# A change to a kernel

A Trainium2 kernel in raw Bass. Each change is traced through the code before it is run; then its result is given, and at the end why.

## The inputs

From the reference program:

~~~python
kernel_name = 'mk_perceiver_d1_seqx_r8_3b9205'
~~~

The reference program's inputs, by name, type and shape:

~~~text
x: float32 [32, 64, 512]
ctx_4096: float32 [32, 128, 512]
L0_xattn_Wq_d: float32 [512, 64]
L0_xattn_W_qk: float32 [64, 512]
L0_xattn_Wkv_d: float32 [512, 32]
L0_xattn_Wv_u: float32 [32, 512]
L0_attn_Wqkv: float32 [512, 384]
L0_attn_bqkv: float32 [384]
L0_attn_Wo: float32 [128, 512]
L0_attn_bo: float32 [512]
L0_ffn_weight: float32 [512, 512]
L0_ffn_hadamard: float32 [512, 512]
~~~

## The kernel

This version passes the check below.

~~~python
from contextlib import ExitStack
import numpy as np
import concourse.bass as bass
from concourse import mybir
F32 = mybir.dt.float32
BF16 = mybir.dt.bfloat16
ALU = mybir.AluOpType
ACT = mybir.ActivationFunctionType
AX = mybir.AxisListType
P = 128
B, SQ, SKV, E = 32, 64, 128, 512
PAIRS = B // 2
EC = E // P
NH, LAT = 16, 32
LQ = E // 8
D2 = E // 4
EPS = 1e-5
ROUND = 1.5 * 2.0 ** 23
QMAX, QMIN, FLOOR = 7.0, -8.0, 1e-5
def perceiver_kernel(nc, x_rows, x_cols, ctx_cols, wq_d, w_qk, wkv_d, wv_u, wqkv, bqkv, wo, bo, weight, hadamard, out):
    with ExitStack() as ctx:
        def sb(name, shape, dt=F32):
            return ctx.enter_context(nc.sbuf_tensor(name, shape, dt))
        def sem(name):
            return ctx.enter_context(nc.semaphore(name))
        wq_raw = sb("wq_raw", [P, EC, LQ])
        wq_c = sb("wq_c", [P, EC, LQ])
        wkv_s = sb("wkv_s", [P, EC, LAT])
        wqk2 = sb("wqk2", [P, E])
        wv_bd = sb("wv_bd", [P, EC, P])
        wqkv_s = sb("wqkv_s", [P, EC, 3 * D2])
        b_qkv = sb("b_qkv", [P, 3])
        wo_s = sb("wo_s", [P, E])
        bo_row = sb("bo_row", [P, E])
        bv_wide = sb("bv_wide", [P, P])
        const_row = sb("const_row", [P, E])
        had_s = sb("had_s", [P, EC, E])
        w_rows = sb("w_rows", [P, EC, E])
        w_neg = sb("w_neg", [P, E])
        tern = sb("tern", [P, EC, E], BF16)
        tern_t = sb("tern_t", [P, EC, E], BF16)
        w_abs = sb("w_abs", [P, EC])
        w_scale = sb("w_scale", [P, EC])
        w_half = sb("w_half", [P, EC])
        w_nhalf = sb("w_nhalf", [P, EC])
        w_wide = sb("w_wide", [P, EC, P])
        scale_row = sb("scale_row", [P, E])
        ident = sb("ident", [P, P])
        ident_b = sb("ident_b", [P, P], BF16)
        fold = sb("fold", [P, LAT])
        fold4 = sb("fold4", [P, 4, LAT])
        mean_w = sb("mean_w", [P, P])
        power = sb("power", [P, 1])
        score_scale = sb("score_scale", [P, 1])
        xt = sb("xt", [P, 2, EC, P])
        ct = sb("ct", [P, 2, EC, 2 * SKV])
        xr = sb("xr", [P, 2, E])
        stat1 = sb("stat1", [P, 6])
        mv1 = sb("mv1", [P, 2])
        var1 = sb("var1", [P, 1])
        rstd1 = sb("rstd1", [P, 1])
        rstd1_d = sb("rstd1_d", [P, 2])
        cq = sb("cq", [P, P])
        ckv_p = sb("ckv_p", [P, 2 * SKV])
        ckv_t = sb("ckv_t", [P, 2, SKV])
        q_t = sb("q_t", [P, 2, EC, SQ])
        ckv_n = sb("ckv_n", [P, 2, 2, LAT])
        mx = sb("mx", [P, 2, 8])
        prob = sb("prob", [P, 2, 8, SKV])
        prob_t = sb("prob_t", [P, 2, 8, P])
        sum_a = sb("sum_a", [P, 2, 8])
        rsum = sb("rsum", [P, EC, 4])
        u_t = sb("u_t", [P, EC, P])
        xm = sb("xm", [P, NH, LAT])
        x2 = sb("x2", [P, E])
        stat2 = sb("stat2", [P, 6])
        mv2 = sb("mv2", [P, 2])
        aux2 = sb("aux2", [P, 2])
        rstd2 = sb("rstd2", [P, 1])
        x2n = sb("x2n", [P, E])
        x2b = sb("x2b", [P, E])
        x2t = sb("x2t", [P, EC, P])
        q2 = sb("q2", [P, P])
        k2 = sb("k2", [P, P])
        v2 = sb("v2", [P, P])
        mx2 = sb("mx2", [P, 1])
        s2s = sb("s2s", [P, SQ])
        p2 = sb("p2", [P, P])
        sum2 = sb("sum2", [P, 1])
        rsum2 = sb("rsum2", [P, 1])
        p2t = sb("p2t", [P, P])
        o2t = sb("o2t", [P, P])
        x3 = sb("x3", [P, 2, E])
        stat3 = sb("stat3", [P, 6])
        mv3 = sb("mv3", [P, 2])
        aux3 = sb("aux3", [P, 2])
        rstd3 = sb("rstd3", [P, 1])
        x3n = sb("x3n", [P, E])
        x3t = sb("x3t", [P, EC, P])
        amax = sb("amax", [P, 1])
        qscale = sb("qscale", [P, 1])
        qinv = sb("qinv", [P, 1])
        z = sb("z", [P, E])
        qi = sb("qi", [P, E], BF16)
        qi_t = sb("qi_t", [P, EC, P], BF16)
        prod = sb("prod", [P, E])
        res = sb("res", [P, 2, E])
        ps = ctx.enter_context(nc.psum_tensor("ps", [P, 8, 512], F32))
        W0, W1, W2, W3 = 4, 5, 6, 7
        qit_bank = ps[:, W3, :].bitcast(BF16)[:, 0:E]
        ld_w = {k: sem("ld_" + k) for k in ("wq", "wkv", "wqk", "wv", "wqkv", "b", "wo", "w", "had")}
        ld_xt = [sem(f"ld_xt{i}") for i in range(2)]
        ld_ct = [sem(f"ld_ct{i}") for i in range(2)]
        ld_xr = [sem(f"ld_xr{i}") for i in range(2)]
        res_free = [sem(f"res_free{i}") for i in range(2)]
        (consts_set, ident_set, zero_wv, mean_made, wq_ready, wabs_done, wscale_done, whalf_done, neg_done,
         tern_done, ternt_made, ternt_read, fold_made, wide_done, row_made, row_read, cb_made, const_ready, bvw_done) = [sem(n) for n in (
            "consts_set", "ident_set", "zero_wv", "mean_made", "wq_ready", "wabs_done", "wscale_done", "whalf_done",
            "neg_done", "tern_done", "ternt_made", "ternt_read", "fold_made", "wide_done", "row_made", "row_read", "cb_made",
            "const_ready", "bvw_done")]
        names = ("cq", "ckvp", "ckvt", "qt", "ckvn", "s", "u", "xo", "x2t", "qkv", "s2", "p2t", "o2t", "wo", "x3t",
                 "had", "qit", "int")
        made = {k: sem("made_" + k) for k in names}
        read = {k: sem("read_" + k) for k in names}
        pt_made, pt_read = sem("pt_made"), [sem("pt_read_act"), sem("pt_read_dve")]
        done = {k: sem("done_" + k) for k in (
            "stat1", "mv1", "var1", "rstd1", "rstd1d", "mx", "exp", "rsum", "xm", "stat2", "mv2", "aux2", "rstd2", "x2n",
            "x2b", "mx2", "s2s", "exp2", "rsum2", "stat3", "mv3", "aux3", "rstd3", "x3n", "amax", "qscale", "qinv", "z",
            "qi", "res")}
        def after(eng, s, pair, per=1):
            if isinstance(pair, int) and pair < 0:
                return
            eng.wait_ge(s, (pair + 1) * per)
        def pipeline(eng, body):
            body(0, 0, 0, True, False, False, False)
            body(1, 0, 1, True, True, False, False)
            body(2, 1, 0, True, True, True, False)
            body(3, 1, 1, True, True, True, True)
            with eng.Fori(2, PAIRS // 2) as j:
                body(j * 2, j, 0, True, True, True, True)
                body(j * 2 + 1, j, 1, True, True, True, True)
            body(PAIRS, PAIRS // 2, 0, False, True, True, True)
            body(PAIRS + 1, PAIRS // 2, 1, False, False, True, True)
            body(PAIRS + 2, PAIRS // 2 + 1, 0, False, False, False, True)
        def pt_copy(eng, copy, a, g):
            eng.wait_ge(pt_made, a * 4 + g + 1)
            after(eng, made["u"], a - 1)
            return copy(prob_t[:, g // 2, 4 * (g % 2):4 * (g % 2) + 4, :],
                        ps[:, g, :].rearrange("p (i t) -> p i t", i=4))
        block = ctx.enter_context(nc.Block())
        @block.sync
        def _(sp):
            def load(pair, par):
                after(sp, made["cq"], pair - 2)
                sp.dma_start(xt[:, par], x_cols[bass.ds(pair, 1)].rearrange("o p c t -> (o p) c t")).then_inc(ld_xt[par], 16)
                after(sp, made["ckvp"], pair - 2)
                sp.dma_start(ct[:, par], ctx_cols[bass.ds(pair, 1)].rearrange("o p c t -> (o p) c t")).then_inc(ld_ct[par], 16)
                after(sp, read["xo"], pair - 2)
                sp.dma_start(xr[:, par], x_rows[bass.ds(pair, 1)].rearrange("o p e -> (o p) e")).then_inc(ld_xr[par], 16)
            def store(pair, par):
                after(sp, done["res"], pair)
                sp.dma_start(out[bass.ds(pair, 1)].rearrange("o p e -> (o p) e"), res[:, par]).then_inc(res_free[par], 16)
            sp.dma_start(wq_raw[:], wq_d.rearrange("(c p) n -> p c n", p=P)).then_inc(ld_w["wq"], 16)
            sp.dma_start(wkv_s[:], wkv_d.rearrange("(c p) n -> p c n", p=P)).then_inc(ld_w["wkv"], 16)
            load(0, 0)
            for r in range(2):
                sp.dma_start(wqk2[64 * r:64 * r + 64, :], w_qk).then_inc(ld_w["wqk"], 16)
            sp.dma_start(w_rows[:], weight.rearrange("(c p) n -> p c n", p=P)).then_inc(ld_w["w"], 16)
            load(1, 1)
            sp.wait_ge(zero_wv, 1)
            for r in range(4):
                sp.dma_start(wv_bd[32 * r:32 * r + 32, :, 32 * r:32 * r + 32],
                             wv_u.rearrange("l (c r d) -> l c r d", c=EC, r=4)[:, :, r, :]).then_inc(ld_w["wv"], 16)
            for s in range(3):
                sp.dma_start(b_qkv[:, s:s + 1], bqkv.rearrange("(s p o) -> s p o", p=P, o=1)[s]).then_inc(ld_w["b"], 16)
            sp.dma_start(bo_row[:], bo.rearrange("(o n) -> o n", o=1).to_broadcast([P, E])).then_inc(ld_w["b"], 16)
            sp.dma_start(wo_s[:], wo).then_inc(ld_w["wo"], 16)
            sp.dma_start(wqkv_s[:], wqkv.rearrange("(c p) n -> p c n", p=P)).then_inc(ld_w["wqkv"], 16)
            sp.dma_start(had_s[:], hadamard.rearrange("(c p) n -> p c n", p=P)).then_inc(ld_w["had"], 16)
            load(2, 0)
            load(3, 1)
            with sp.Fori(2, PAIRS // 2) as j:
                load(j * 2, 0)
                store(j * 2 - 4, 0)
                load(j * 2 + 1, 1)
                store(j * 2 - 3, 1)
            for p in range(PAIRS - 4, PAIRS):
                store(p, p % 2)
            for par in range(2):
                sp.wait_ge(res_free[par], 16 * (1 + PAIRS // 2))
        @block.gpsimd
        def _(pool):
            nc.gpsimd.memset(mean_w[:], 1.0 / E).then_inc(consts_set, 1)
            nc.gpsimd.memset(power[:], -0.5).then_inc(consts_set, 1)
            nc.gpsimd.memset(score_scale[:], float(LAT) ** -0.5).then_inc(consts_set, 1)
            nc.gpsimd.memset(ident[:], 0.0).then_inc(ident_set, 1)
            nc.gpsimd.memset(ident_b[:], 0.0).then_inc(ident_set, 1)
            nc.gpsimd.memset(p2[:], 0.0).then_inc(consts_set, 1)
            pool.wait_ge(ident_set, 2)
            for m in (ident, ident_b):
                nc.gpsimd.affine_select(out=m[:], in_=m[:], compare_op=ALU.not_equal, fill=1.0, base=0,
                                        pattern=[[-1, P]], channel_multiplier=1).then_inc(ident_set, 1)
            nc.gpsimd.memset(wv_bd[:], 0.0).then_inc(zero_wv, 1)
            pool.wait_ge(consts_set, 4)
            for par in range(2):
                nc.gpsimd.memset(res[:, par, 0:1], 0.0).then_inc(res_free[par], 16)
            def body(n, k, par, has_n, has_n1, has_n2, has_n3):
                n1, n2, n3 = n - 1, n - 2, n - 3
                if has_n2:
                    after(pool, done["aux3"], n2)
                    after(pool, made["x3t"], n2 - 1)
                    nc.gpsimd.tensor_tensor(rstd3[:], aux3[:, 0:1], power[:], ALU.pow).then_inc(done["rstd3"], 1)
                    pool.wait_ge(consts_set, 4)
                    after(pool, done["rstd3"], n2)
                    nc.gpsimd.tensor_scalar(x3n[:], x3[:, par], aux3[:, 1:2], rstd3[:], ALU.add, ALU.mult)\
                        .then_inc(done["x3n"], 1)
                if has_n:
                    after(pool, done["var1"], n)
                    after(pool, done["rstd1d"], n - 1)
                    nc.gpsimd.tensor_tensor(rstd1[:], var1[:], power[:], ALU.pow).then_inc(done["rstd1"], 1)
                    after(pool, done["rstd1"], n)
                    after(pool, done["exp"], n - 1, 2)
                    for bb in range(2):
                        for half in range(2):
                            rows = slice(64 * bb, 64 * bb + 64)
                            last = nc.gpsimd.tensor_tensor(rstd1_d[64 * half:64 * half + 64, bb:bb + 1],
                                                           rstd1[rows, :], score_scale[rows, :], ALU.mult)
                    last.then_inc(done["rstd1d"], 1)
                    after(pool, done["rstd1d"], n)
                if has_n3:
                    after(pool, read["int"], n3)
                    pool.wait_ge(res_free[1 - par], (k - 1 if par == 0 else k) * 16)
                    nc.gpsimd.tensor_tensor(res[:, 1 - par], prod[:], x3[:, 1 - par], ALU.add).then_inc(done["res"], 1)
                if has_n1:
                    after(pool, done["aux2"], n1)
                    after(pool, made["x2t"], n1 - 1)
                    nc.gpsimd.tensor_tensor(rstd2[:], aux2[:, 0:1], power[:], ALU.pow).then_inc(done["rstd2"], 1)
                    pool.wait_ge(consts_set, 4)
                    after(pool, done["rstd2"], n1)
                    nc.gpsimd.tensor_scalar(x2n[:], x2[:], aux2[:, 1:2], rstd2[:], ALU.add, ALU.mult)\
                        .then_inc(done["x2n"], 1)
                    if isinstance(n1, int) and n1 == 0:
                        pool.wait_ge(const_ready, 1)
                    after(pool, read["wo"], n1 - 1)
                    nc.gpsimd.tensor_tensor(x2b[:], x2[:], const_row[:], ALU.add).then_inc(done["x2b"], 1)
            pipeline(pool, body)
        @block.scalar
        def _(act):
            def copy(dst, src):
                return nc.scalar.activation(dst, src, ACT.Copy)
            def exp_a(n, bb):
                act.wait_ge(read["s"], n * 2 + 1 + bb)
                for i in range(8):
                    last = nc.scalar.activation(prob[:, bb, i], prob[:, bb, i], ACT.Exp, scale=rstd1_d[:, bb:bb + 1],
                                                accum_out=sum_a[:, bb, i:i + 1])
                last.then_inc(done["exp"], 1)
            def body(n, k, par, has_n, has_n1, has_n2, has_n3):
                n1, n2 = n - 1, n - 2
                if has_n:
                    after(act, made["cq"], n)
                    after(act, made["qt"], n - 1)
                    copy(cq[:], ps[:, W2, 0:P]).then_inc(read["cq"], 1)
                if has_n1:
                    pt_copy(act, copy, n1, 0).then_inc(pt_read[0], 1)
                if has_n2:
                    after(act, done["s2s"], n2)
                    after(act, made["p2t"], n2 - 1)
                    after(act, done["rsum2"], n2 - 1)
                    for bb in range(2):
                        h = slice(64 * bb, 64 * bb + 64)
                        last = nc.scalar.activation(p2[h, h], s2s[h, :], ACT.Exp, scale=float(D2) ** -0.5,
                                                    accum_out=sum2[h, :])
                        last.then_inc(done["exp2"], 1)
                if has_n:
                    after(act, made["ckvp"], n)
                    after(act, made["ckvt"], n - 1)
                    copy(ckv_p[:], ps[:, W0, 0:2 * SKV]).then_inc(read["ckvp"], 1)
                if has_n1:
                    pt_copy(act, copy, n1, 2).then_inc(pt_read[0], 1)
                if has_n2:
                    after(act, made["p2t"], n2)
                    after(act, made["o2t"], n2 - 1)
                    copy(p2t[:], ps[:, W1, 0:P]).then_inc(read["p2t"], 1)
                if has_n:
                    after(act, made["ckvt"], n)
                    after(act, made["s"], n - 1, 2)
                    copy(ckv_t[:], ps[:, W0, 0:2 * SKV].rearrange("p (b k) -> p b k", b=2)).then_inc(read["ckvt"], 1)
                    after(act, made["qt"], n)
                    copy(q_t[:], ps[:, W2, :].rearrange("p (c b q) -> p b c q", c=EC, b=2)).then_inc(read["qt"], 1)
                if has_n2:
                    after(act, made["o2t"], n2)
                    after(act, made["wo"], n2 - 1)
                    copy(o2t[:], ps[:, W1, 0:P]).then_inc(read["o2t"], 1)
                if has_n:
                    act.wait_ge(ld_w["b"], 64)
                    after(act, made["ckvn"], n)
                    after(act, made["u"], n - 2)
                    copy(ckv_n[:, par], ps[:, W0, 0:2 * LAT].rearrange("p (b l) -> p b l", b=2))\
                        .then_inc(read["ckvn"], 1)
                if has_n1:
                    after(act, made["u"], n1)
                    after(act, made["xo"], n1 - 1)
                    copy(u_t[:], ps[:, W0, :].rearrange("p (c t) -> p c t", c=EC)).then_inc(read["u"], 1)
                if has_n2:
                    after(act, made["x3t"], n2)
                    after(act, made["had"], n2 - 1)
                    copy(x3t[:], ps[:, W1, :].rearrange("p (c t) -> p c t", c=EC)).then_inc(read["x3t"], 1)
                if has_n1:
                    after(act, made["x2t"], n1)
                    after(act, made["qkv"], n1 - 1)
                    copy(x2t[:], ps[:, W2, :].rearrange("p (c t) -> p c t", c=EC)).then_inc(read["x2t"], 1)
                if has_n:
                    after(act, done["rstd1d"], n)
                    after(act, done["rsum"], n1)
                    exp_a(n, 0)
                if has_n1:
                    after(act, made["qkv"], n1)
                    after(act, made["s2"], n1 - 1)
                    after(act, made["o2t"], n1 - 1)
                    nc.scalar.activation(q2[:], ps[:, W0, 0:P], ACT.Identity, bias=b_qkv[:, 0:1])
                    nc.scalar.activation(k2[:], ps[:, W0, P:2 * P], ACT.Identity, bias=b_qkv[:, 1:2])
                    copy(v2[:], ps[:, W0, 2 * P:3 * P]).then_inc(read["qkv"], 1)
                if has_n:
                    exp_a(n, 1)
            pipeline(act, body)
        @block.vector
        def _(dve):
            V = nc.vector
            dve.wait_ge(mean_made, 1)
            V.tensor_tensor(wq_c[:], wq_raw[:], ps[:, W0, 0:LQ].unsqueeze(1).to_broadcast([P, EC, LQ]),
                            ALU.subtract).then_inc(wq_ready, 1)
            dve.wait_ge(ident_set, 4)
            V.tensor_reduce(fold[:], ident[:].rearrange("p (r l) -> p l r", r=4), AX.X, ALU.add).then_inc(fold_made, 1)
            dve.wait_ge(fold_made, 1)
            V.tensor_copy(fold4[:], fold[:].unsqueeze(1).to_broadcast([P, 4, LAT])).then_inc(fold_made, 1)
            def ternary_scales():
                dve.wait_ge(ld_w["w"], 16)
                V.tensor_reduce(w_abs[:], w_rows[:], AX.X, ALU.add, apply_absolute_value=True).then_inc(wabs_done, 1)
                dve.wait_ge(wabs_done, 1)
                V.tensor_scalar(w_scale[:], w_abs[:], 1.0 / E, FLOOR, ALU.mult, ALU.max).then_inc(wscale_done, 1)
                dve.wait_ge(wscale_done, 1)
                V.tensor_scalar(w_half[:], w_scale[:], 0.5, None, ALU.mult)
                V.tensor_scalar(w_nhalf[:], w_scale[:], -0.5, None, ALU.mult).then_inc(whalf_done, 1)
                V.tensor_copy(w_wide[:], w_scale[:].unsqueeze(2).to_broadcast([P, EC, P])).then_inc(wide_done, 1)
            def ternary_weights():
                dve.wait_ge(whalf_done, 1)
                for c in range(EC):
                    if c:
                        dve.wait_ge(tern_done, c)
                    V.tensor_scalar(w_neg[:], w_rows[:, c, :], w_nhalf[:, c:c + 1], None, ALU.is_lt)\
                        .then_inc(neg_done, 1)
                    dve.wait_ge(neg_done, c + 1)
                    V.scalar_tensor_tensor(tern[:, c, :], w_rows[:, c, :], w_half[:, c:c + 1], w_neg[:], ALU.is_gt,
                                           ALU.subtract).then_inc(tern_done, 1)
            def set_tern_t(half):
                dve.wait_ge(ternt_made, half + 1)
                V.tensor_copy(tern_t[:, 2 * half:2 * half + 2, :],
                              ps[:, W1 if half == 0 else W3, :].bitcast(BF16).rearrange("p (c o) -> p c o", c=2))\
                    .then_inc(ternt_read, 1)
            def stats(src, stat, mv, aux, key, pair):
                V.bn_stats(stat[:], src).then_inc(done["stat" + key], 1)
                dve.wait_ge(ld_w["w"], 16)
                after(dve, done["stat" + key], pair)
                V.bn_aggr(mv[:], stat[:]).then_inc(done["mv" + key], 1)
                after(dve, done["mv" + key], pair)
                after(dve, done["x" + key + "n"], pair - 1)
                V.tensor_scalar(aux[:, 1:2], mv[:, 0:1], -1.0, None, ALU.mult)
                V.tensor_scalar(aux[:, 0:1], mv[:, 1:2], EPS, None, ALU.add).then_inc(done["aux" + key], 1)
            def body(n, k, par, has_n, has_n1, has_n2, has_n3):
                n1, n2, n3 = n - 1, n - 2, n - 3
                if has_n3:
                    after(dve, made["had"], n3)
                    V.tensor_reduce(amax[:], ps[:, W3, :], AX.X, ALU.max, apply_absolute_value=True)\
                        .then_inc(done["amax"], 1)
                    after(dve, done["amax"], n3)
                    after(dve, read["int"], n3 - 1)
                    V.tensor_scalar(qscale[:], amax[:], FLOOR, 1.0 / QMAX, ALU.max, ALU.mult)\
                        .then_inc(done["qscale"], 1)
                    after(dve, done["qscale"], n3)
                    V.reciprocal(qinv[:], qscale[:]).then_inc(done["qinv"], 1)
                    after(dve, done["qinv"], n3)
                    V.tensor_scalar(z[:], ps[:, W3, :], qinv[:], ROUND, ALU.mult, ALU.add).then_inc(read["had"], 1)
                    after(dve, read["had"], n3)
                    after(dve, made["qit"], n3 - 1)
                    V.tensor_scalar(qi[:], z[:], ROUND, QMAX, ALU.subtract, ALU.min).then_inc(done["qi"], 1)
                if has_n2:
                    after(dve, made["s2"], n2)
                    V.tensor_reduce(mx2[:], ps[:, W1, 0:SQ], AX.X, ALU.max).then_inc(done["mx2"], 1)
                    after(dve, done["mx2"], n2)
                    after(dve, done["exp2"], n2 - 1, 2)
                    V.tensor_scalar(s2s[:], ps[:, W1, 0:SQ], mx2[:], None, ALU.subtract).then_inc(done["s2s"], 1)
                if has_n1:
                    pt_copy(dve, V.tensor_copy, n1, 1).then_inc(pt_read[1], 1)
                if has_n3:
                    after(dve, made["qit"], n3)
                    after(dve, made["int"], n3 - 1)
                    V.tensor_scalar(qi_t[:], qit_bank.rearrange("p (c t) -> p c t", c=EC), QMIN, None, ALU.max)\
                        .then_inc(read["qit"], 1)
                if has_n1:
                    pt_copy(dve, V.tensor_copy, n1, 3).then_inc(pt_read[1], 1)
                    after(dve, done["exp"], n1, 2)
                    after(dve, done["xm"], n1 - 1)
                    for bb in range(2):
                        for half in range(2):
                            last = V.reciprocal(
                                rsum[64 * bb:64 * bb + 64, half::2, :],
                                sum_a[64 * half:64 * half + 64, bb, :].rearrange("p (r c) -> p c r", r=4))
                    last.then_inc(done["rsum"], 1)
                if has_n2:
                    after(dve, done["exp2"], n2, 2)
                    after(dve, read["wo"], n2 - 1)
                    V.reciprocal(rsum2[:], sum2[:]).then_inc(done["rsum2"], 1)
                    after(dve, made["wo"], n2)
                    after(dve, done["rsum2"], n2)
                    after(dve, done["x2b"], n2)
                    after(dve, done["res"], n2 - 2)
                    V.scalar_tensor_tensor(x3[:, par], ps[:, W1, :], rsum2[:], x2b[:], ALU.mult, ALU.add)\
                        .then_inc(read["wo"], 1)
                if has_n2:
                    after(dve, read["wo"], n2)
                    stats(x3[:, par], stat3, mv3, aux3, "3", n2)
                if has_n:
                    after(dve, made["cq"], n)
                    dve.wait_ge(ld_xr[par], (k + 1) * 16)
                    V.bn_stats(stat1[:], xr[:, par]).then_inc(done["stat1"], 1)
                    dve.wait_ge(ld_w["wq"], 16)
                    after(dve, done["stat1"], n)
                    V.bn_aggr(mv1[:], stat1[:]).then_inc(done["mv1"], 1)
                    after(dve, done["mv1"], n)
                    after(dve, done["rstd1"], n - 1)
                    V.tensor_scalar(var1[:], mv1[:, 1:2], EPS, None, ALU.add).then_inc(done["var1"], 1)
                if has_n3:
                    after(dve, made["int"], n3)
                    after(dve, done["res"], n3 - 1)
                    V.scalar_tensor_tensor(prod[:], ps[:, W3, :], qscale[:], scale_row[:], ALU.mult, ALU.mult)\
                        .then_inc(read["int"], 1)
                if has_n1:
                    after(dve, made["xo"], n1)
                    after(dve, done["x2b"], n1 - 1)
                    V.tensor_tensor(xm[:], ps[:, W2, :].rearrange("p (h d) -> p h d", h=NH),
                                    rsum[:].rearrange("p c (r o) -> p (c r) o", o=1).to_broadcast([P, NH, LAT]), ALU.mult)\
                        .then_inc(done["xm"], 1)
                    after(dve, done["xm"], n1)
                    V.tensor_tensor(x2[:], xm[:].rearrange("p h d -> p (h d)"), xr[:, 1 - par], ALU.add)\
                        .then_inc(read["xo"], 1)
                    after(dve, read["xo"], n1)
                    stats(x2[:], stat2, mv2, aux2, "2", n1)
                if isinstance(n, int) and n == 1:
                    dve.wait_ge(cb_made, 1)
                    V.tensor_tensor(const_row[:], ps[:, W3, :], bo_row[:], ALU.add).then_inc(const_ready, 1)
                    set_tern_t(0)
                def less_max(bb):
                    s_b = ps[:, 0:4, 256 * bb:256 * bb + 256].rearrange("p r (h k) -> p r h k", h=2)
                    V.tensor_reduce(mx[:, bb].rearrange("p (r h) -> p r h", r=4), s_b, AX.X, ALU.max)\
                        .then_inc(done["mx"], 1)
                    if bb == 0:
                        after(dve, pt_made, n - 1, 4)
                    dve.wait_ge(done["mx"], n * 2 + 1 + bb)
                    V.tensor_tensor(prob[:, bb].rearrange("p (r h) k -> p r h k", r=4), s_b,
                                    mx[:, bb].rearrange("p (r h o) -> p r h o", r=4, o=1)
                                    .to_broadcast([P, 4, 2, SKV]), ALU.subtract).then_inc(read["s"], 1)
                if isinstance(n, int) and n == 0:
                    ternary_scales()
                if has_n:
                    after(dve, made["s"], n, 2)
                    less_max(0)
                    less_max(1)
                if isinstance(n, int) and n == 0:
                    ternary_weights()
                    dve.wait_ge(ld_w["b"], 64)
                    V.tensor_copy(bv_wide[:], b_qkv[:, 2:3].to_broadcast([P, P])).then_inc(bvw_done, 1)
                if isinstance(n, int) and n == 1:
                    set_tern_t(1)
                    dve.wait_ge(row_made, 1)
                    V.tensor_copy(scale_row[:], ps[:, W1, :]).then_inc(row_read, 1)
            pipeline(dve, body)
        @block.tensor
        def _(pe):
            pe.wait_ge(consts_set, 4)
            pe.wait_ge(ld_w["wq"], 16)
            for c in range(EC):
                mm = pe.matmul(ps[:, W0, 0:LQ], mean_w[:], wq_raw[:, c, :], start=(c == 0), stop=(c == EC - 1))
            mm.then_inc(mean_made, 1)
            pe.wait_ge(ident_set, 4)
            pe.wait_ge(wq_ready, 1)
            for key, count in (("wkv", 1), ("wqk", 2)):
                pe.wait_ge(ld_w[key], 16 * count)
            pe.wait_ge(fold_made, 2)
            def ternary_transposed(half):
                pe.wait_ge(tern_done, EC)
                bank = ps[:, W1 if half == 0 else W3, :].bitcast(BF16)
                for c in range(2):
                    for o in range(EC):
                        mm = pe.transpose(bank[:, (EC * c + o) * P:(EC * c + o + 1) * P],
                                          tern[:, o, (2 * half + c) * P:(2 * half + c + 1) * P], ident_b[:])
                mm.then_inc(ternt_made, 1)
            def wide_rows_first():
                pe.wait_ge(bvw_done, 1)
                pe.wait_ge(ld_w["wo"], 16)
                pe.matmul(ps[:, W3, :], bv_wide[:], wo_s[:], start=True, stop=True).then_inc(cb_made, 1)
                ternary_transposed(0)
            def wide_rows_second():
                pe.wait_ge(const_ready, 1)
                ternary_transposed(1)
                pe.wait_ge(wide_done, 1)
                pe.wait_ge(ternt_read, 1)
                for o in range(EC):
                    mm = pe.matmul(ps[:, W1, o * P:(o + 1) * P], w_wide[:, o, :], ident[:], start=True, stop=True)
                mm.then_inc(row_made, 1)
            def body(n, k, par, has_n, has_n1, has_n2, has_n3):
                n1, n2, n3 = n - 1, n - 2, n - 3
                def scores(bb, h):
                    for r in range(4):
                        g = slice(32 * r, 32 * r + 32)
                        mm = pe.matmul(ps[:, r, 256 * bb + P * h:256 * bb + P * h + P],
                                       q_t[g, bb, 2 * h:2 * h + 2, :].rearrange("p c q -> p (c q)"),
                                       ckv_t[g, bb, :], start=True, stop=True)
                    if h:
                        mm.then_inc(made["s"], 1)
                def had(ch):
                    mm = pe.matmul(ps[:, W3, :], x3t[:, ch, :], had_s[:, ch, :], start=(ch == 0), stop=(ch == EC - 1))
                    if ch == EC - 1:
                        mm.then_inc(made["had"], 1)
                def weighted(bb):
                    for r in range(4):
                        mm = pe.matmul(ps[32 * r:32 * r + 32, W0, :].rearrange("p (c t) -> p c t", c=EC)
                                       [:, :, 64 * bb:64 * bb + 64],
                                       ckv_n[:, 1 - par, bb, :],
                                       prob_t[:, bb, 2 * r:2 * r + 2, :].rearrange("p i (h q) -> p (i h) q", h=2),
                                       start=True, stop=True)
                    if bb:
                        mm.then_inc(made["u"], 1)
                def integers(ch):
                    mm = pe.matmul(ps[:, W3, :], qi_t[:, ch, :], tern_t[:, ch, :], start=(ch == 0), stop=(ch == EC - 1))
                    if ch == EC - 1:
                        mm.then_inc(made["int"], 1)
                def transposed(g):
                    if g % 2 == 0:
                        pe.wait_ge(done["exp"], n1 * 2 + g // 2 + 1)
                    for i in range(4):
                        mm = pe.transpose(ps[:, g, i * P:(i + 1) * P], prob[:, g // 2, 4 * (g % 2) + i, :], ident[:])
                    mm.then_inc(pt_made, 1)
                if has_n:
                    pe.wait_ge(ld_xt[par], (k + 1) * 16)
                    after(pe, read["x2t"], n2)
                    if isinstance(n, int) and n == 1:
                        after(pe, read["qt"], n1)
                    for i in range(2):
                        for t in range(2):
                            ch = 2 * t + i
                            mm = pe.matmul(ps[64 * t:64 * t + 64, W2, 0:P], wq_c[:, ch, :], xt[:, par, ch, :],
                                           start=(i == 0), stop=(i == 1))
                    mm.then_inc(made["cq"], 1)
                if has_n1:
                    after(pe, read["s"], n1, 2)
                    transposed(0)
                    transposed(1)
                if has_n2:
                    after(pe, read["qkv"], n2)
                    after(pe, read["x3t"], n3)
                    if isinstance(n, int) and n == 2:
                        pe.wait_ge(row_read, 1)
                    for bb in range(2):
                        h = slice(64 * bb, 64 * bb + 64)
                        mm = pe.matmul(ps[h, W1, 0:SQ], q2[:, h], k2[:, h], start=True, stop=True)
                    mm.then_inc(made["s2"], 1)
                if has_n:
                    pe.wait_ge(ld_ct[par], (k + 1) * 16)
                    after(pe, read["qkv"], n2)
                    if isinstance(n, int) and n == 1:
                        after(pe, read["ckvn"], n1)
                    for ch in range(EC):
                        mm = pe.matmul(ps[32 * ch:32 * ch + 32, W0, 0:2 * SKV], wkv_s[:, ch, :], ct[:, par, ch, :],
                                       start=True, stop=True)
                    mm.then_inc(made["ckvp"], 1)
                if has_n1:
                    transposed(2)
                    transposed(3)
                if has_n3:
                    after(pe, done["qi"], n3)
                    for ch in range(EC):
                        mm = pe.transpose(qit_bank[:, ch * P:(ch + 1) * P], qi[:, ch * P:(ch + 1) * P], ident_b[:])
                    mm.then_inc(made["qit"], 1)
                if has_n:
                    after(pe, read["cq"], n)
                    for ch in range(EC):
                        mm = pe.matmul(ps[:, W2, ch * P:(ch + 1) * P], wqk2[:, ch * P:(ch + 1) * P], cq[:],
                                       start=True, stop=True)
                    mm.then_inc(made["qt"], 1)
                if has_n2:
                    after(pe, done["exp2"], n2, 2)
                    pe.transpose(ps[:, W1, 0:P], p2[:], ident[:]).then_inc(made["p2t"], 1)
                if has_n:
                    after(pe, read["ckvp"], n)
                    pe.matmul(ps[:, W0, 0:2 * SKV], fold4[:].rearrange("p r l -> p (r l)"), ckv_p[:], start=True,
                              stop=True).then_inc(made["ckvt"], 1)
                if has_n3:
                    after(pe, read["qit"], n3)
                    integers(0)
                    integers(1)
                if has_n2:
                    after(pe, read["p2t"], n2)
                    pe.matmul(ps[:, W1, 0:P], v2[:], p2t[:], start=True, stop=True).then_inc(made["o2t"], 1)
                if has_n3:
                    integers(2)
                    integers(3)
                if has_n:
                    pe.wait_ge(ident_set, 4)
                    after(pe, read["ckvt"], n)
                    for bb in range(2):
                        mm = pe.transpose(ps[:, W0, bb * LAT:(bb + 1) * LAT], ckv_t[0:LAT, bb, :], ident[0:LAT, 0:LAT])
                    mm.then_inc(made["ckvn"], 1)
                if has_n2:
                    after(pe, read["o2t"], n2)
                    pe.matmul(ps[:, W1, :], o2t[:], wo_s[:], start=True, stop=True).then_inc(made["wo"], 1)
                if has_n1:
                    after(pe, read["ckvn"], n if has_n else n1)
                    for bb in range(2):
                        for i in range(2):
                            pe.wait_ge(pt_read[i], n1 * 2 + bb + 1)
                        weighted(bb)
                if has_n:
                    after(pe, read["qt"], n)
                    for i in range(2):
                        after(pe, pt_read[i], n1, 2)
                    scores(0, 0)
                if has_n1:
                    after(pe, read["u"], n1)
                    if has_n:
                        after(pe, read["qt"], n)
                    if isinstance(n, int) and n == 1:
                        pe.wait_ge(ld_w["wv"], 64)
                    for ch in range(EC):
                        mm = pe.matmul(ps[:, W2, ch * P:(ch + 1) * P], u_t[:, ch, :], wv_bd[:, ch, :], start=True,
                                       stop=True)
                    mm.then_inc(made["xo"], 1)
                if has_n:
                    scores(0, 1)
                    scores(1, 0)
                if isinstance(n, int) and n == 1:
                    wide_rows_first()
                if has_n2:
                    after(pe, done["x3n"], n2)
                    after(pe, read["wo"], n2)
                    for ch in range(EC):
                        mm = pe.transpose(ps[:, W1, ch * P:(ch + 1) * P], x3n[:, ch * P:(ch + 1) * P], ident[:])
                    mm.then_inc(made["x3t"], 1)
                if has_n:
                    scores(1, 1)
                if has_n2:
                    after(pe, read["x3t"], n2)
                    after(pe, read["int"], n3)
                    if isinstance(n, int) and n == 2:
                        pe.wait_ge(ternt_read, 2)
                        pe.wait_ge(ld_w["had"], 16)
                    had(0)
                    had(1)
                if has_n1:
                    after(pe, done["x2n"], n1)
                    after(pe, read["xo"], n1)
                    for ch in range(EC):
                        mm = pe.transpose(ps[:, W2, ch * P:(ch + 1) * P], x2n[:, ch * P:(ch + 1) * P], ident[:])
                    mm.then_inc(made["x2t"], 1)
                if isinstance(n, int) and n == 1:
                    wide_rows_second()
                if has_n2:
                    had(2)
                    had(3)
                if has_n1:
                    after(pe, read["x2t"], n1)
                    after(pe, read["u"], n1)
                    if isinstance(n, int) and n == 1:
                        pe.wait_ge(ld_w["wqkv"], 16)
                    for s in range(3):
                        for ch in range(EC):
                            w, xc = wqkv_s[:, ch, s * P:(s + 1) * P], x2t[:, ch, :]
                            mm = pe.matmul(ps[:, W0, s * P:(s + 1) * P], w if s < 2 else xc, xc if s < 2 else w,
                                           start=(ch == 0), stop=(ch == EC - 1))
                    mm.then_inc(made["qkv"], 1)
            pipeline(pe, body)
def kernel(x, ctx_4096, L0_xattn_Wq_d, L0_xattn_W_qk, L0_xattn_Wkv_d, L0_xattn_Wv_u, L0_attn_Wqkv, L0_attn_bqkv,
           L0_attn_Wo, L0_attn_bo, L0_ffn_weight, L0_ffn_hadamard):
    import concourse.bacc as bacc
    from concourse.bass_utils import run_bass_kernel_spmd
    x = np.asarray(x)
    cx = np.asarray(ctx_4096)
    x_rows = np.ascontiguousarray(x.reshape(PAIRS, P, E))
    x_cols = np.ascontiguousarray(x.reshape(PAIRS, P, EC, P).transpose(0, 3, 2, 1))
    ctx_cols = np.ascontiguousarray(cx.reshape(PAIRS, 2 * SKV, EC, P).transpose(0, 3, 2, 1))
    named = [("x_rows", x_rows), ("x_cols", x_cols), ("ctx_cols", ctx_cols), ("wq_d", L0_xattn_Wq_d),
             ("w_qk", L0_xattn_W_qk), ("wkv_d", L0_xattn_Wkv_d), ("wv_u", L0_xattn_Wv_u), ("wqkv", L0_attn_Wqkv),
             ("bqkv", L0_attn_bqkv), ("wo", L0_attn_Wo), ("bo", L0_attn_bo), ("weight", L0_ffn_weight),
             ("hadamard", L0_ffn_hadamard)]
    nc = bacc.Bacc("TRN2", target_bir_lowering=False, num_devices=1)
    arrays, args = {}, []
    for name, a in named:
        a = np.ascontiguousarray(a)
        arrays[name] = a
        args.append(nc.dram_tensor(name, a.shape, mybir.dt.from_np(a.dtype), kind="ExternalInput").ap())
    args.append(nc.dram_tensor("y", (PAIRS, P, E), F32, kind="ExternalOutput").ap())
    perceiver_kernel(nc, *args)
    r = run_bass_kernel_spmd(nc, [arrays], core_ids=[0])
    return r.results[0]["y"].reshape(B, SQ, E)
~~~

## The check

Each version is built for the chip and then run in the instruction-level simulator with its race detector on. The run must end, and the outputs must be finite and agree with the reference within bounds. A version can fail by a data race, a semaphore race, a deadlock, NaN or inf, wrong values, a read of memory that it has not written, or a refusal by the build. The simulator fills memory that was never written with NaN and refuses most reads of bytes that still belong to an earlier tile. The race detector takes semaphore waits and drains, with what follows from them, as order. Queue order serves between TensorE's matmuls and transposes, except in the row-tile case below; on another engine it does not order a compute instruction's write after an earlier compute instruction's read, whatever the distance. It also counts as data races, when nothing orders them, two engines on one PSUM bank and 32-partition quadrant, reads included; two matmuls from different row tiles of one tiling mode into one bank and quadrant; and two Pool instructions in which different Q7 cores both read or both write the same 16 partitions, the cores being counted from each operand's start partition. A wait on an engine's compute instruction covers its earlier compute instructions. Most reads of SBUF or PSUM bytes last written under another tensor's name are refused, padding included.

## Change 1, to the kernel above

~~~diff
--- before.py
+++ after.py
@@ -368,6 +368,16 @@
                 V.tensor_scalar(aux[:, 0:1], mv[:, 1:2], EPS, None, ALU.add).then_inc(done["aux" + key], 1)
             def body(n, k, par, has_n, has_n1, has_n2, has_n3):
                 n1, n2, n3 = n - 1, n - 2, n - 3
+                def less_max(bb):
+                    dve.wait_ge(made["s"], n * 2 + 1 + bb)
+                    s_b = ps[:, 2 * bb:2 * bb + 2, :].rearrange("p j (i k) -> p (j i) k", k=SKV)
+                    V.tensor_reduce(mx[:, bb], s_b, AX.X, ALU.max)\
+                        .then_inc(done["mx"], 1)
+                    if bb == 0:
+                        after(dve, pt_made, n - 1, 4)
+                    dve.wait_ge(done["mx"], n * 2 + 1 + bb)
+                    V.tensor_tensor(prob[:, bb], s_b, mx[:, bb].unsqueeze(2).to_broadcast([P, 8, SKV]), ALU.subtract)\
+                        .then_inc(read["s"], 1)
                 if has_n3:
                     after(dve, made["had"], n3)
                     V.tensor_reduce(amax[:], ps[:, W3, :], AX.X, ALU.max, apply_absolute_value=True)\
@@ -391,34 +401,6 @@
                     V.tensor_scalar(s2s[:], ps[:, W1, 0:SQ], mx2[:], None, ALU.subtract).then_inc(done["s2s"], 1)
                 if has_n1:
                     pt_copy(dve, V.tensor_copy, n1, 1).then_inc(pt_read[1], 1)
-                if has_n3:
-                    after(dve, made["qit"], n3)
-                    after(dve, made["int"], n3 - 1)
-                    V.tensor_scalar(qi_t[:], qit_bank.rearrange("p (c t) -> p c t", c=EC), QMIN, None, ALU.max)\
-                        .then_inc(read["qit"], 1)
-                if has_n1:
-                    pt_copy(dve, V.tensor_copy, n1, 3).then_inc(pt_read[1], 1)
-                    after(dve, done["exp"], n1, 2)
-                    after(dve, done["xm"], n1 - 1)
-                    for bb in range(2):
-                        for half in range(2):
-                            last = V.reciprocal(
-                                rsum[64 * bb:64 * bb + 64, half::2, :],
-                                sum_a[64 * half:64 * half + 64, bb, :].rearrange("p (r c) -> p c r", r=4))
-                    last.then_inc(done["rsum"], 1)
-                if has_n2:
-                    after(dve, done["exp2"], n2, 2)
-                    after(dve, read["wo"], n2 - 1)
-                    V.reciprocal(rsum2[:], sum2[:]).then_inc(done["rsum2"], 1)
-                    after(dve, made["wo"], n2)
-                    after(dve, done["rsum2"], n2)
-                    after(dve, done["x2b"], n2)
-                    after(dve, done["res"], n2 - 2)
-                    V.scalar_tensor_tensor(x3[:, par], ps[:, W1, :], rsum2[:], x2b[:], ALU.mult, ALU.add)\
-                        .then_inc(read["wo"], 1)
-                if has_n2:
-                    after(dve, read["wo"], n2)
-                    stats(x3[:, par], stat3, mv3, aux3, "3", n2)
                 if has_n:
                     after(dve, made["cq"], n)
                     dve.wait_ge(ld_xr[par], (k + 1) * 16)
@@ -430,10 +412,43 @@
                     after(dve, done["rstd1"], n - 1)
                     V.tensor_scalar(var1[:], mv1[:, 1:2], EPS, None, ALU.add).then_inc(done["var1"], 1)
                 if has_n3:
+                    after(dve, made["qit"], n3)
+                    after(dve, made["int"], n3 - 1)
+                    V.tensor_scalar(qi_t[:], qit_bank.rearrange("p (c t) -> p c t", c=EC), QMIN, None, ALU.max)\
+                        .then_inc(read["qit"], 1)
+                if has_n1:
+                    pt_copy(dve, V.tensor_copy, n1, 3).then_inc(pt_read[1], 1)
+                    after(dve, done["exp"], n1, 2)
+                    after(dve, done["xm"], n1 - 1)
+                    for bb in range(2):
+                        for half in range(2):
+                            last = V.reciprocal(
+                                rsum[64 * bb:64 * bb + 64, half::2, :],
+                                sum_a[64 * half:64 * half + 64, bb, :].rearrange("p (r c) -> p c r", r=4))
+                    last.then_inc(done["rsum"], 1)
+                if has_n2:
+                    after(dve, done["exp2"], n2, 2)
+                    after(dve, read["wo"], n2 - 1)
+                    V.reciprocal(rsum2[:], sum2[:]).then_inc(done["rsum2"], 1)
+                if has_n3:
                     after(dve, made["int"], n3)
                     after(dve, done["res"], n3 - 1)
                     V.scalar_tensor_tensor(prod[:], ps[:, W3, :], qscale[:], scale_row[:], ALU.mult, ALU.mult)\
                         .then_inc(read["int"], 1)
+                if has_n2:
+                    after(dve, made["wo"], n2)
+                    after(dve, done["rsum2"], n2)
+                    after(dve, done["x2b"], n2)
+                    after(dve, done["res"], n2 - 2)
+                    V.scalar_tensor_tensor(x3[:, par], ps[:, W1, :], rsum2[:], x2b[:], ALU.mult, ALU.add)\
+                        .then_inc(read["wo"], 1)
+                if has_n2:
+                    after(dve, read["wo"], n2)
+                    stats(x3[:, par], stat3, mv3, aux3, "3", n2)
+                if isinstance(n, int) and n == 0:
+                    ternary_scales()
+                if has_n:
+                    less_max(0)
                 if has_n1:
                     after(dve, made["xo"], n1)
                     after(dve, done["x2b"], n1 - 1)
@@ -449,21 +464,7 @@
                     dve.wait_ge(cb_made, 1)
                     V.tensor_tensor(const_row[:], ps[:, W3, :], bo_row[:], ALU.add).then_inc(const_ready, 1)
                     set_tern_t(0)
-                def less_max(bb):
-                    s_b = ps[:, 0:4, 256 * bb:256 * bb + 256].rearrange("p r (h k) -> p r h k", h=2)
-                    V.tensor_reduce(mx[:, bb].rearrange("p (r h) -> p r h", r=4), s_b, AX.X, ALU.max)\
-                        .then_inc(done["mx"], 1)
-                    if bb == 0:
-                        after(dve, pt_made, n - 1, 4)
-                    dve.wait_ge(done["mx"], n * 2 + 1 + bb)
-                    V.tensor_tensor(prob[:, bb].rearrange("p (r h) k -> p r h k", r=4), s_b,
-                                    mx[:, bb].rearrange("p (r h o) -> p r h o", r=4, o=1)
-                                    .to_broadcast([P, 4, 2, SKV]), ALU.subtract).then_inc(read["s"], 1)
-                if isinstance(n, int) and n == 0:
-                    ternary_scales()
-                if has_n:
-                    after(dve, made["s"], n, 2)
-                    less_max(0)
+                if has_n:
                     less_max(1)
                 if isinstance(n, int) and n == 0:
                     ternary_weights()
@@ -512,7 +513,8 @@
                 def scores(bb, h):
                     for r in range(4):
                         g = slice(32 * r, 32 * r + 32)
-                        mm = pe.matmul(ps[:, r, 256 * bb + P * h:256 * bb + P * h + P],
+                        col = 256 * (r % 2) + P * h
+                        mm = pe.matmul(ps[:, 2 * bb + r // 2, col:col + P],
                                        q_t[g, bb, 2 * h:2 * h + 2, :].rearrange("p c q -> p (c q)"),
                                        ckv_t[g, bb, :], start=True, stop=True)
                     if h:
@@ -552,7 +554,6 @@
                                            start=(i == 0), stop=(i == 1))
                     mm.then_inc(made["cq"], 1)
                 if has_n1:
-                    after(pe, read["s"], n1, 2)
                     transposed(0)
                     transposed(1)
                 if has_n2:
@@ -624,6 +625,7 @@
                     for i in range(2):
                         after(pe, pt_read[i], n1, 2)
                     scores(0, 0)
+                    scores(0, 1)
                 if has_n1:
                     after(pe, read["u"], n1)
                     if has_n:
@@ -635,7 +637,6 @@
                                        stop=True)
                     mm.then_inc(made["xo"], 1)
                 if has_n:
-                    scores(0, 1)
                     scores(1, 0)
                 if isinstance(n, int) and n == 1:
                     wide_rows_first()
~~~

### Trace

1. Hunks in order.
- H1: `less_max` moves to the top of the DVE body. It now waits `made["s"] >= 2n+1+bb` and reads `ps[:, 2*bb:2*bb+2, :]` as [P, 8, 128], so banks 0-1 for bb=0 and banks 2-3 for bb=1. It writes `mx[:, bb]` and `prob[:, bb]`.
- H2: the `qi_t`, `pt_copy` g=3, `rsum`, `rsum2`, `x3` and stats "3" blocks leave their place ahead of the stat1 block.
- H3: those blocks return after stat1. `prod` (W3) now precedes `x3` (W1). `ternary_scales()` and `less_max(0)` now come before the `xm`/`x2` block.
- H4: the old `less_max` and the wait `after(dve, made["s"], n, 2)` go. `less_max(1)` stays at the end.
- H5: `scores` writes bank `2*bb + r//2`, columns `256*(r%2) + 128*h`, where it wrote bank `r` before.
- H6: PE drops `after(pe, read["s"], n1, 2)` ahead of `transposed(0)`.
- H7, H8: `scores(0, 1)` moves up to follow `scores(0, 0)`, ahead of the `xo` matmuls.

2. H5, operands. In `scores`, `g = slice(32 * r, 32 * r + 32)` cuts both `q_t[g, bb, 2*h:2*h+2, :]` and `ckv_t[g, bb, :]`. The contraction is 32 deep and starts at partition 32r. The stationary operand has 2 × 64 = 128 columns, so the output covers partitions 0-127, all four quadrants. The Trainium skill, "TensorE: Matmul & The Clock Gate", states that the row of the tile position comes from the partition at which the operands start in SBUF, and that such K=32 matmuls run concurrently. The four values of r are therefore four row tiles of one tiling mode.

3. H5, banks by hand for `scores(0, 0)` at n=0:
- r=0: rows 0-31, bank 0, columns 0-127.
- r=1: rows 32-63, bank 0, columns 256-383.
- r=2: rows 64-95, bank 1, columns 0-127.
- r=3: rows 96-127, bank 1, columns 256-383.

Before the change these went to banks 0, 1, 2, 3, one bank per row tile across all four calls. Every slice is in bounds, the highest being 256 + 128 + 128 = 512 columns.

4. Does anything order r=0 against r=1 in bank 0? The loop body holds only `g = ...`, `col = ...` and `pe.matmul(...)`. The sole increment is `if h: mm.then_inc(made["s"], 1)`, after the loop, and PE never waits on `made["s"]`. The waits ahead of the call, `after(pe, read["qt"], n)` and `after(pe, pt_read[i], n1, 2)`, come before r=0 and do not stand between r=0 and r=1. Only queue order links them, and the check excludes queue order across row tiles. The Trainium skill, "PSUM — Partial Sum Buffer", states that different row tiles may not access one bank at the same time, that software must synchronise them, and that disjoint columns do not avoid a collision. The pair r=0, r=1 is a bank conflict on all four quadrants of bank 0, and r=2, r=3 repeat it on bank 1. `scores(0, 1)` follows at once and puts row tile 0 (columns 128-255) behind row tile 1 in bank 0 with no wait either. The same holds in banks 2-3 for bb=1, and on every trip with `has_n`, n = 0 to 15.

5. Is that point reached at n=0? PE waits on `wq_ready`, `fold_made >= 2` and `ld_xt[0] >= 16`, then issues cq, ckvp, qt, ckvt and ckvn, each answered by an ACT copy. None of these lines is changed. DVE at n=0 waits `made["cq"] >= 1`, runs stat1, then `ternary_scales()`, which needs only `ld_w["w"]`, then `less_max(0)` on `made["s"] >= 1`. PE needs nothing from those DVE lines to reach `scores(0, 0)`, and the `pt_read` waits are skipped for n1 = -1. The conflict is met in the first trip.

6. H1, layout. The view `p j (i k) -> p (j i) k` gives slot 4j + i. The matmul (r, h) has j = r//2 and i = 2*(r%2) + h, so slot = 4*(r//2) + 2*(r%2) + h = 2r + h, for example r=3, h=1 gives 7. The old `(r h)` view gave the same 2r + h, so `prob`, `sum_a` and `weighted` see the same order. The merge of j and i is regular, since the j step of 512 equals 4 × 128. All eight slots are written under `ps` before the read.

7. H1, the count. `made["s"]` rises once at `scores(0, 1)` and once at `scores(1, 1)`: values 1, 2 at n=0, then 15, 16 at n=7, then 31, 32 at n=15. The waits 2n+1 and 2n+2 match. `less_max(0)` reads banks 0-1 while `scores(1, h)` writes banks 2-3, so these two engines stay apart. `transposed(0)` of the next trip is the next writer of bank 0, taken up below.

8. H6, the dropped wait. `transposed(0)` waits `done["exp"] >= 2*n1 + 1`, and `exp_a(n1, 0)` waits `read["s"] >= 2*n1 + 1`, the subtraction that last reads banks 0-1. That chain covers g=0 and g=1, the latter behind the same wait in the PE queue. `transposed(2)` waits `done["exp"] >= 2*n1 + 2`, behind `read["s"] >= 2*n1 + 2`, the last read of banks 2-3. With n1=0 the values are 1 and 2. The `done["exp"]` wait closes this one.

9. H3 and H7, is there a cycle? Trip n=5, DVE order against PE order:
- stat1 needs `made["cq"]`, the first PE group, and `done["rstd1"]` of n=4, which Pool issues on `var1` of n=4.
- `qi_t` needs `made["qit"]`, which PE issues after `done["qi"]` from the top of the DVE body.
- `prod` needs `made["int"] >= 3`. PE issues `integers(3)` after `read["qit"]` and `read["p2t"]`, both available. It also needs `done["res"] >= 2`, from Pool trip 4.
- `x3` needs `made["wo"]`, issued after ckvn.
- `less_max(0)` needs `scores(0, 1)`, which needs `read["qt"]` and `pt_read[1] >= 10`, given by the earlier g=3 copy.
- `xm` needs `made["xo"]`, issued after `read["u"]` from ACT.

ACT's `exp_a(5, 0)` waits on `read["s"] >= 11` and comes after its `x2t` copy, which depends on `x2n` and so on DVE's later stats "2", none of which waits on that exp. No cycle appears.

10. H3, other neighbours. `less_max(0)` overwrites `prob[:, 0]` after `pt_made >= 4n`, the transposes that read it. `less_max(1)` sits behind that same DVE wait. `mx[:, 0]` is rewritten one trip after its reader, whose `read["s"]` reaches DVE through `done["exp"]` in the `rsum` block. `prod` keeps `done["res"]` and `made["int"]`. Stat1 writes `var1` behind `done["rstd1"]` of n-1, unchanged. At n=1 the W1 and W3 setup (`const_row`, `set_tern_t(0)`) keeps its own waits, and `wide_rows_first` still follows `scores(1, 0)` and needs `bvw_done` from trip 0. These stay closed.

11. Weighing. The reordered DVE body, the new counts and the dropped wait all close, and the values would keep their layout. One fault stands, certain on every schedule: matmuls r=0 and r=1 of `scores(0, 0)` write bank 0 from different row tiles with no semaphore between them, in trip 0. The builder is raw Bass with legal operands, and no printed line points to a refusal. The forecast is a data race reported as a PSUM bank conflict at the first `scores` call.

Verdict before the run: it fails with a data race (chance of passing: 3 in 100).

### Result

The version failed with a data race.

~~~text
PsumBankConflict: PSUM bank conflict (core 0): PE WRITE(ps) and the earlier PE WRITE(ps) both use PSUM bank 0, partitions 0-31, and nothing orders them: the earlier instruction is PE instruction #20 and engine PE is only synchronized with PE instructions through #17. PSUM collision: two Tensor Engine matmuls from different row tiles (stationary operands at SBUF partitions 0 and 32, tiling mode 32x128) write the same PSUM bank quadrant (partitions 0-127 and 0-127) without ordering. The PE array runs different row tiles of one tiling mode concurrently; on trn2 this is NRT error 1004 (PSUM_COLLISION) at 4 or more fp32 columns per matmul and silently wrong sums at 1-2 columns.
Prior Instruction I-1406 :  PE Matmult wait:S[read_qt]>=1 out=[dt.float32@ps_set:[[4096, 128], [1, 128]]] in=[dt.float32@ckv_t_set:[[256, 32], [1, 128]], dt.float32@q_t_set:[[512, 32], [1, 128]]] start_tensor_calc=True stop_tensor_calc=True tile_size=(32, 128) tile_position=(0, 0) 
Current Instruction I-1407 :  PE Matmult out=[dt.float32@ps_set+256:[[4096, 128], [1, 128]]] in=[dt.float32@ckv_t_set+8192:[[256, 32], [1, 128]], dt.float32@q_t_set+16384:[[512, 32], [1, 128]]] start_tensor_calc=True stop_tensor_calc=True tile_size=(32, 128) tile_position=(32, 0) 
~~~

## Trying a fix

Step 4 already found this fault. Instruction #20 is the r=0 matmul of `scores(0, 0)`, at position (0, 0); the current one is r=1, at (32, 0) and offset 256 in bank 0. PE is synchronized only through #17, the ckvt matmul that the wait on `read["ckvt"]` covers, and no wait stands between r=0 and r=1.

~~~diff
--- before.py
+++ after.py
@@ -127,5 +127,5 @@
             "stat1", "mv1", "var1", "rstd1", "rstd1d", "mx", "exp", "rsum", "xm", "stat2", "mv2", "aux2", "rstd2", "x2n",
             "x2b", "mx2", "s2s", "exp2", "rsum2", "stat3", "mv3", "aux3", "rstd3", "x3n", "amax", "qscale", "qinv", "z",
-            "qi", "res")}
+            "qi", "res", "tiles")}
         def after(eng, s, pair, per=1):
             if isinstance(pair, int) and pair < 0:
@@ -511,13 +511,15 @@
             def body(n, k, par, has_n, has_n1, has_n2, has_n3):
                 n1, n2, n3 = n - 1, n - 2, n - 3
-                def scores(bb, h):
-                    for r in range(4):
+                def scores(bb, odd):
+                    if odd:
+                        pe.wait_ge(done["tiles"], n * 2 + 1 + bb)
+                    for r in (odd, odd + 2):
                         g = slice(32 * r, 32 * r + 32)
-                        col = 256 * (r % 2) + P * h
-                        mm = pe.matmul(ps[:, 2 * bb + r // 2, col:col + P],
-                                       q_t[g, bb, 2 * h:2 * h + 2, :].rearrange("p c q -> p (c q)"),
-                                       ckv_t[g, bb, :], start=True, stop=True)
-                    if h:
-                        mm.then_inc(made["s"], 1)
+                        for h in range(2):
+                            col = 256 * odd + P * h
+                            mm = pe.matmul(ps[:, 2 * bb + r // 2, col:col + P],
+                                           q_t[g, bb, 2 * h:2 * h + 2, :].rearrange("p c q -> p (c q)"),
+                                           ckv_t[g, bb, :], start=True, stop=True)
+                    mm.then_inc(made["s"] if odd else done["tiles"], 1)
                 def had(ch):
                     mm = pe.matmul(ps[:, W3, :], x3t[:, ch, :], had_s[:, ch, :], start=(ch == 0), stop=(ch == EC - 1))
~~~

Each call now holds two row tiles in different banks, and the odd call waits for the even call's completion before entering those banks. The new semaphore reaches 2n+1 and 2n+2, matching the waits, and depends on PE alone, so no cycle arises. `made["s"]` still rises twice per trip and slots stay 2r+h. The remaining risk is a reordered DVE write-after-read that the first conflict hid; `mv1` appears covered through `pt_made`, making a pass likely. Chance of passing: 88 in 100.

The patched version passed the check.

The pass confirms that the wait on `done["tiles"]` orders the row tiles, and that the reordered DVE body holds under the detector; the patched version was not run on a chip. The patch cures the fault and keeps the split banks, so `less_max(0)` can still start before `scores(1, 1)`. It gives up the overlap of four row tiles within a bank pair: each `scores` call now holds two. The dropped `read["s"]` wait was not tested alone.

## Why change 1 failed

The rule comes from the Trainium skill, "PSUM — Partial Sum Buffer": matmuls from different row tiles may not write one bank and quadrant unless software orders them. Before the change no wait was needed, since `ps[:, r, ...]` gave each row tile its own bank.

A chip would be harmed: the page reports error 1004 at 4 or more fp32 columns per matmul, and these write 128.

The trace in hindsight. Step 4 decided it, on the banks counted in step 3, and step 5 rightly placed it in trip 0.

Step 10 left the read of `rsum` by `xm` unexamined. Moving stat1 ahead of the `rsum` block took stat1's waits on DVE's own semaphores out from between the write of `rsum` and that read. At n=1 (`has_n2` false) `less_max(0)`'s wait on `done["mx"]` stands between, and at n=16 the `x3` waits do. Either wait covers the earlier `rsum` writes, so that read stays ordered.

The first run stopped in trip 0. The patched version ran through every trip, so the closures in steps 7 to 10 now have a passing run behind them, with two row tiles per `scores` call instead of four.

To carry over. When a change remaps the PSUM output of matmuls whose operands start at partitions 32r, list the bank for each r. Two row tiles of one tiling mode in one bank and quadrant must be ordered by a semaphore wait or a drain between them, even at disjoint columns.
